# A change to a kernel

A Trainium2 kernel in raw Bass. Each change is traced through the code before it is run; then its result is given, and at the end why.

## The inputs

From the reference program:

~~~python
kernel_name = 'mk_seq_preln_d4_jaxref_r8_07a5ff'
~~~

The reference program's inputs, by name, type and shape:

~~~text
L0_attn_x: float32 [16, 256, 128]
L0_attn_Wqkv: float32 [384, 128]
L0_attn_Wproj: float32 [128, 128]
L0_attn_bproj: float32 [128]
L0_ffn_w_gate: int32 [384, 128]
L0_ffn_w_up: int32 [384, 128]
L0_ffn_w_down: int32 [128, 384]
L1_attn_Wqkv: float32 [128, 384]
L1_attn_bqkv: float32 [384]
L1_attn_Wout: float32 [128, 128]
L1_attn_bout: float32 [128]
L1_ffn_router_w: float32 [16, 128]
L1_ffn_correction_bias: float32 [16]
L1_ffn_gate_w: float32 [16, 128, 32]
L1_ffn_up_w: float32 [16, 128, 32]
L1_ffn_down_w: float32 [16, 32, 128]
L1_ffn_shared_gate_w: float32 [256, 128]
L1_ffn_shared_up_w: float32 [256, 128]
L1_ffn_shared_down_w: float32 [128, 256]
L2_attn_in_proj_w: float32 [128, 128]
L2_attn_conv_w: float32 [128, 1, 4]
L2_attn_conv_b: float32 [128]
L2_attn_W_q: float32 [128, 128]
L2_attn_W_k: float32 [128, 128]
L2_attn_W_v: float32 [128, 128]
L2_attn_W_alpha: float32 [128, 128]
L2_attn_b_alpha: float32 [128]
L2_attn_W_beta: float32 [128, 128]
L2_attn_b_beta: float32 [128]
L2_attn_out_proj_w: float32 [128, 128]
L2_ffn_W1: float32 [512, 128]
L2_ffn_b1: float32 [512]
L2_ffn_W2: float32 [128, 512]
L2_ffn_b2: float32 [128]
L3_attn_Wr: float32 [128, 2]
L3_attn_br: float32 [2]
L3_attn_step_bias: float32 [3]
L3_attn_ln1_g: float32 [128]
L3_attn_ln1_b: float32 [128]
L3_attn_ln2_g: float32 [128]
L3_attn_ln2_b: float32 [128]
L3_attn_ls1: float32 [128]
L3_attn_ls2: float32 [128]
L3_attn_Wqkv: float32 [128, 384]
L3_attn_Wout: float32 [128, 128]
L3_attn_Wgate: float32 [128, 128]
L3_attn_Win_ssm: float32 [128, 256]
L3_attn_conv_w: float32 [128, 1, 4]
L3_attn_conv_b: float32 [128]
L3_attn_Wout_ssm: float32 [128, 128]
L3_attn_Wg: float32 [128, 8]
L3_attn_W1: float32 [8, 128, 256]
L3_attn_W2: float32 [8, 256, 128]
L3_attn_W3: float32 [8, 128, 256]
L3_ffn_router_kernel_DE: float32 [128, 8]
L3_ffn_kernel_gating_EDF: float32 [8, 128, 256]
L3_ffn_kernel_up_EDF: float32 [8, 128, 256]
L3_ffn_kernel_down_EFD: float32 [8, 256, 128]
~~~

## The kernel

This version passes the check below. Parts that the changes do not touch are left out, as marked.

~~~python
from contextlib import ExitStack
import numpy as np
import concourse.bass as bass
from concourse import mybir
F32 = mybir.dt.float32
F32R = mybir.dt.float32r
BF16 = mybir.dt.bfloat16
I32 = mybir.dt.int32
ALU = mybir.AluOpType
ACT = mybir.ActivationFunctionType
AX = mybir.AxisListType
P = 128
BATCH, T, C = 16, 256, 128
TILES = BATCH * T // P
BLK = 512
NBLK = BATCH * T // BLK
# ... lines 17 to 37 left out
class Signal:
    def __init__(self, sem, per, base):
        self.sem, self.per, self.base = sem, per, base
    def at(self, it, k=None):
        return self.base + it * self.per + (self.per if k is None else k)
def begun(it):
    return not isinstance(it, int) or it > 0
def over(eng, n, body):
    body(0)
    with eng.Fori(1, n) as it:
        body(it)
def over_late(eng, n, body, late):
    body(0, lambda: None)
    with eng.Fori(1, n) as it:
        body(it, lambda: late(it - 1))
    late(n - 1)
class Kernel:
    def __init__(self, nc, ctx, dram):
# ... lines 56 to 59 left out
        self.ps = ctx.enter_context(nc.psum_tensor("ps", [P, 8, 512], F32))
        self.X = self.sb("X", [P, TILES, C])
        self.XT = self.sb("XT", [P, TILES * P])
# ... lines 63 to 65 left out
        self.scr2 = self.sb("scr2", [P, 9728])
# ... lines 67 to 70 left out
        at = 4096
        for name in ("l0", "l1a", "l1f"):
# ... lines 73 to 77 left out
        self.alloc_pack("l3m", self.scr2[:, 0:width["l3m"]])
# ... lines 79 to 81 left out
        self.stats = self.sb("stats", [P, 4, 6])
# ... lines 83 to 89 left out
        self.arrive = {n: self.sem("arrive_" + n) for n in
                       ("x", "const", "mask", "l0", "wint", "l1a", "l1f", "l2a", "l2f", "l3a", "l3m", "l3f")}
        self.stored = self.sem("stored")
        self.phase_end = self.sem("phase_end")
    def sb(self, name, shape, dt=F32):
        return self.ctx.enter_context(self.nc.sbuf_tensor(name, shape, dt))
    def sem(self, name):
        self.nsem += 1
        return self.ctx.enter_context(self.nc.semaphore(name))
    def signals(self, blocks, **per):
        found = {}
        for name, n in per.items():
            if name not in self.events:
                self.events[name] = [self.sem(name), 1 if name in PRIMED else 0]
            sem, base = self.events[name]
            found[name] = Signal(sem, n, base)
            self.events[name][1] = base + n * blocks
        return found
    def alloc_pack(self, name, ap):
        at, views = 0, {}
# ... lines 110 to 114 left out
    def carve(self, *shapes, base=None):
        out, at = [], 0
        base = self.scr if base is None else base
        for s in shapes:
            n = int(np.prod(s))
            v = base[:, at:at + n]
# ... lines 121 to 128 left out
        assert at <= base.shape[1], (at, base.shape)
        return out
    def step(self, pool):
        pool.tensor_tensor(self.neghalf[:, 62:63], self.neghalf[:, 60:61], self.neghalf[:, 61:62], ALU.add)
        pool.drain()
    def add_phase(self, **engines):
        self.phases.append(engines)
    def run(self, eng, name):
        for n, ph in enumerate(self.phases):
            if name in ph:
                ph[name](eng)
            if n < len(self.phases) - 1:
                eng.drain().then_inc(self.phase_end, 1)
                eng.wait_ge(self.phase_end, 5 * (n + 1))
def bc(ap, shape):
    return ap.broadcast_to(shape)
class Norm:
    def __init__(self, k, tiles, bank, router=None, tail_t=None, scale=None, shift=None, src=None):
        self.k, self.J, self.bank, self.router, self.tail_t = k, tiles, bank, router, tail_t
        self.scale, self.shift, self.src = scale, shift, src
        self.e = k.signals(TILES // tiles, var_ready=1, rstd_ready=1, xn_ready=1, turned=1, xt_ready=1,
                           **(dict(kept=1, logits_ready=1, logits_read=1) if router is not None else {}))
    def rows(self, it, j):
        return self.k.X[:, it * self.J + j, :] if self.src is None else self.src(it * self.J + j)
    def stats(self, dve, it):
        k, nc = self.k, self.k.nc
        for j in range(self.J):
            dve.bn_stats(k.stats[:, j, :], self.rows(it, j))
        dve.drain()
        for j in range(self.J):
            dve.bn_aggr(k.mv[:, j, :], k.stats[:, j, :])
        dve.drain()
        if begun(it):
            dve.wait_ge(self.e["rstd_ready"].sem, self.e["rstd_ready"].at(it - 1))
        dve.tensor_scalar_add(k.vare[:, 0:self.J], k.mv[:, 0:self.J, 1], LN_EPS).then_inc(self.e["var_ready"].sem, 1)
    def normalise(self, dve, it):
        k = self.k
        dve.wait_ge(self.e["rstd_ready"].sem, self.e["rstd_ready"].at(it))
        if begun(it):
            dve.wait_ge(self.e["turned"].sem, self.e["turned"].at(it - 1))
        for j in range(self.J):
            ins = dve.tensor_scalar(k.xn[:, j, :], self.rows(it, j), k.mv[:, j, 0:1], k.rstd[:, j:j + 1],
                                    ALU.subtract, ALU.mult)
        ins.then_inc(self.e["xn_ready"].sem, 1)
    def dve(self, dve, it):
        self.stats(dve, it)
        self.normalise(dve, it)
    def pool_rstd(self, pool, it):
        k = self.k
        pool.wait_ge(self.e["var_ready"].sem, self.e["var_ready"].at(it))
        if begun(it):
# ... lines 180 to 182 left out
    def pool_keep(self, pool, it):
        k = self.k
        pool.wait_ge(self.e["xt_ready"].sem, self.e["xt_ready"].at(it))
        k.step(pool)
        pool.tensor_copy(k.XT[:, bass.ts(it, self.J * P)], self.tail_t).then_inc(self.e["kept"].sem, 1)
    def pool(self, pool, it):
        self.pool_rstd(pool, it)
        if self.router is not None:
            self.pool_keep(pool, it)
    def pe(self, pe, it):
        k = self.k
        pe.wait_ge(self.e["xn_ready"].sem, self.e["xn_ready"].at(it))
        if begun(it):
            pe.wait_ge(self.e["xt_ready"].sem, self.e["xt_ready"].at(it - 1))
        for j in range(self.J):
            ins = pe.transpose(k.ps[:, self.bank, j * P:(j + 1) * P], k.xn[:, j, :], k.w["const"]["ident"])
        ins.then_inc(self.e["turned"].sem, 1)
    def pe_route(self, pe, it):
        k = self.k
        pe.wait_ge(self.e["xt_ready"].sem, self.e["xt_ready"].at(it))
        if begun(it):
# ... lines 204 to 209 left out
    def act(self, act, it):
        k = self.k
        act.wait_ge(self.e["turned"].sem, self.e["turned"].at(it))
        src = k.ps[:, self.bank, 0:self.J * P]
        if self.router is not None:
            if begun(it):
                act.wait_ge(self.e["kept"].sem, self.e["kept"].at(it - 1))
            if begun(it):
                act.wait_ge(self.e["logits_ready"].sem, self.e["logits_ready"].at(it - 1))
            dst = self.tail_t
        else:
            dst = k.XT[:, bass.ts(it, self.J * P)]
        if self.scale is None:
            act.activation(dst, src, ACT.Copy).then_inc(self.e["xt_ready"].sem, 1)
        else:
            act.activation(dst, src, ACT.Identity, bias=self.shift, scale=self.scale).then_inc(self.e["xt_ready"].sem, 1)
    def act_route(self, act, it):
        k = self.k
        n = self.router.shape[1]
        act.wait_ge(self.e["logits_ready"].sem, self.e["logits_ready"].at(it))
        for j in range(self.J):
            ins = act.activation(k.logits[:, it * self.J + j, 0:n], k.ps[:, self.bank, j * n:(j + 1) * n], ACT.Copy)
        ins.then_inc(self.e["logits_read"].sem, 1)
def phase_setup(k):
    nc = k.nc
    ln = Norm(k, 4, 0)
    def sp(sp):
        for name in ("const", "l0"):
            sp.dma_start(k.wload[name], k.dram[name]).then_inc(k.arrive[name], 16)
        sp.dma_start(k.X[:, :, :], k.dram["x"]).then_inc(k.arrive["x"], 16)
        sp.dma_start(k.wint, k.dram["wint"]).then_inc(k.arrive["wint"], 16)
        sp.dma_start(k.mpack[:, :], k.dram["mask"]).then_inc(k.arrive["mask"], 16)
        for name in ("l1a", "l1f", "l2a", "l2f", "l3a"):
            sp.dma_start(k.wload[name], k.dram[name]).then_inc(k.arrive[name], 16)
    def pool(pool):
        for name in PRIMED:
            pool.sem_inc(k.events[name][0], 1)
        pool.memset(k.neghalf[:, :], -0.5)
        pool.drain()
        over(pool, NBLK, lambda it: ln.pool(pool, it))
        pool.wait_ge(k.arrive["wint"], 16)
        pool.tensor_copy(k.wl0f, k.wint)
        pool.drain()
        pool.tensor_scalar(k.wl0f, k.wl0f, 1.0 / 127.0, None, ALU.mult)
        pool.drain()
    def dve(dve):
        dve.wait_ge(k.arrive["x"], 16)
        over(dve, NBLK, lambda it: ln.dve(dve, it))
        dve.wait_ge(k.arrive["const"], 16)
    def act(act):
        over(act, NBLK, lambda it: ln.act(act, it))
    def pe(pe):
        pe.wait_ge(k.arrive["const"], 16)
        over(pe, NBLK, lambda it: ln.pe(pe, it))
# ... lines 264 to 388 stand in the diff
    nc, ps = k.nc, k.ps
    outs = chunks // per_y
    routed_sig = dict(spread=routed, spread_read=routed) if routed else {}
    gated = b1 is None
    e = k.signals(NBLK, gu_ready=chunks, h_ready=chunks, down_done=chunks, y_read=outs, rows_done=1,
                  **(dict(act_ready=chunks) if gated else {}), **routed_sig)
    sil, hT, acc, hu, tmp = k.carve((2, 512), (2, 512), (4, 128), (512,), (4, 128))
    gate, up, down = w
    read, normed, turned, routes = (1, 4, 6, 8) if outs > 1 else (-1, 1, 2, 4)
    def pe(pe):
        if pre:
            pre(pe)
        def gu(it, c):
            if c >= 2:
                pe.wait_ge(e["h_ready"].sem, e["h_ready"].at(it, c - 1))
            else:
                if begun(it):
                    pe.wait_ge(e["h_ready"].sem, e["h_ready"].at(it - 1, chunks - 1 + c))
            if c < routed:
                if c:
                    pe.wait_ge(e["spread_read"].sem, e["spread_read"].at(it, c))
                else:
                    if begun(it):
                        pe.wait_ge(e["spread_read"].sem, e["spread_read"].at(it - 1))
            x = k.XT[:, bass.ts(it, BLK)]
            s = 2 * (c % 2)
            ins = pe.matmul(ps[:, s, :], gate[:, c * P:(c + 1) * P], x, start=True, stop=True)
            if gated:
                ins = pe.matmul(ps[:, s + 1, :], up[:, c * P:(c + 1) * P], x, start=True, stop=True)
            ins.then_inc(e["gu_ready"].sem, 1)
            if c < routed:
                pe.matmul(ps[:, 6, :], k.w["const"]["sel16"][0:16, c * P:(c + 1) * P],
                          comb_t[0:16, bass.ts(it, BLK)], start=True, stop=True).then_inc(e["spread"].sem, 1)
        def dn(it, c):
            y = c // per_y
            pe.wait_ge(e["h_ready"].sem, e["h_ready"].at(it, c + 1))
            if c % per_y == 0:
                if y >= 2:
                    pe.wait_ge(e["y_read"].sem, e["y_read"].at(it, y - 1))
                else:
                    if begun(it):
                        pe.wait_ge(e["y_read"].sem, e["y_read"].at(it - 1, outs - 1 + y if outs > 1 else 1))
            for j in range(4):
                ins = pe.matmul(ps[:, 4 + y % 2, j * P:(j + 1) * P], hT[:, c % 2, j * P:(j + 1) * P],
                                down[:, c * P:(c + 1) * P], start=(c % per_y == 0 and j == 0),
                                stop=(c % per_y == per_y - 1), skip_group_check=True)
            ins.then_inc(e["down_done"].sem, 1)
        def body(it, late):
            gu(it, 0)
            gu(it, 1)
            dn(it, 0)
            for c in range(2, chunks):
                gu(it, c)
                dn(it, c - 1)
                if c == turned:
                    late(0)
                if c == routes:
                    late(1)
            dn(it, chunks - 1)
        def late(it, stage):
            if ln and stage == 0:
                ln.pe(pe, it)
            if ln and stage == 1 and ln.router is not None:
                ln.pe_route(pe, it)
        over_staged(pe, NBLK, body, late, 2)
    def act(act):
        def one(it, c):
            act.wait_ge(e["gu_ready"].sem, e["gu_ready"].at(it, c + 1))
            if gated:
                if c >= 2:
                    act.wait_ge(e["h_ready"].sem, e["h_ready"].at(it, c - 1))
                else:
                    if begun(it):
                        act.wait_ge(e["h_ready"].sem, e["h_ready"].at(it - 1, chunks - 1 + c))
                act.activation(sil[:, c % 2, :], ps[:, 2 * (c % 2), :], func).then_inc(e["act_ready"].sem, 1)
            else:
                if c >= 2:
                    act.wait_ge(e["down_done"].sem, e["down_done"].at(it, c - 1))
                else:
                    if begun(it):
                        act.wait_ge(e["down_done"].sem, e["down_done"].at(it - 1, chunks - 1 + c))
                act.activation(hT[:, c % 2, :], ps[:, 2 * (c % 2), :], func, bias=b1[:, c:c + 1]).then_inc(e["h_ready"].sem, 1)
        def body(it, late):
            one(it, 0)
            one(it, 1)
            for c in range(2, chunks):
                one(it, c)
                if c == turned:
                    late(0)
                if c == routes:
                    late(1)
        def late(it, stage):
            if ln and stage == 0:
                ln.act(act, it)
            if ln and stage == 1 and ln.router is not None:
                ln.act_route(act, it)
        over_staged(act, NBLK, body, late, 2)
    def dve(dve):
# ... lines 487 to 497 left out
        def body(it, late):
            if read < 0:
                late(0)
            for c in range(chunks):
                if gated:
# ... lines 503 to 505 left out
                    else:
                        if begun(it):
# ... lines 508 to 520 left out
                if c == read:
                    late(0)
                if c == read + 1:
# ... lines 524 to 526 left out
        def late(it, stage):
            if stage == 0:
# ... lines 529 to 532 left out
                finish(dve, it, acc, tmp, e)
                dve.drain().then_inc(e["rows_done"].sem, 1)
            if stage == 1 and ln:
                ln.stats(dve, it)
            if stage == 2 and ln:
                ln.normalise(dve, it)
        if consts:
            consts.dve(dve)
        over_staged(dve, NBLK, body, late, 3)
    def pool(pool):
        if ln:
            over(pool, NBLK, lambda it: ln.pool(pool, it))
        if consts:
            consts.pool(pool)
    k.add_phase(pe=pe, act=act, dve=dve, pool=pool,
                **({"sp": store(e)} if store else {"sp": consts.sp} if consts else {}))
def tiles4(ap):
    return ap.rearrange("p (j c) -> p j c", c=P)
def row4(ap, n=4):
    return ap.rearrange("p (a c) -> p a c", a=1).broadcast_to([P, n, ap.shape[1]])
def pick_first_max(dve, v, code, work, picked):
    top, eq = work
    n, m = v.shape[1], v.shape[2]
    dve.tensor_reduce(top[:, 0:n], v, AX.X, ALU.max)
    dve.drain()
    dve.tensor_tensor(eq, v, spread_last(top[:, 0:n], m), ALU.is_equal)
    dve.drain()
    dve.tensor_tensor(eq, eq, row4(code, n), ALU.mult)
    dve.drain()
    dve.tensor_reduce(top[:, n:2 * n], eq, AX.X, ALU.max)
    dve.drain()
    dve.tensor_tensor(picked, eq, spread_last(top[:, n:2 * n], m), ALU.is_equal)
    dve.drain()
    dve.tensor_scalar(eq, picked, -BIG, None, ALU.mult)
    dve.drain()
    dve.tensor_tensor(v, v, eq, ALU.add)
    dve.drain()
def spread_last(ap, m):
    return ap.rearrange("p (n a) -> p n a", a=1).broadcast_to([P, ap.shape[1], m])
def phase_route_groups(k, comb_t):
    nc, ps, cst, w = k.nc, k.ps, k.w["const"], k.w["l1f"]
    e = k.signals(1, bounded=1, score_exp=1, combined=1)
    t = k.signals(NBLK, staged=1, comb_turned=1, comb_kept=1)
    expn, score, sb, eq, picked, sel, top, gs, g1, g2, geq, stage = k.carve(
        (32, 16), (32, 16), (32, 16), (32, 16), (32, 16), (32, 16), (256,), (32, 4), (32, 4), (32, 4), (32, 4), (4, 16))
    def act(act):
        act.wait_ge(e["bounded"].sem, e["bounded"].at(0))
        act.activation(expn, expn, ACT.Exp, scale=-1.0).then_inc(e["score_exp"].sem, 1)
        def body(it):
            act.wait_ge(t["comb_turned"].sem, t["comb_turned"].at(it))
            act.activation(comb_t[0:16, bass.ts(it, BLK)], ps[0:16, 0, :], ACT.Copy).then_inc(t["comb_kept"].sem, 1)
        over(act, NBLK, body)
    def pe(pe):
        pe.wait_ge(e["combined"].sem, e["combined"].at(0))
        def body(it):
            pe.wait_ge(t["staged"].sem, t["staged"].at(it))
            if begun(it):
                pe.wait_ge(t["comb_kept"].sem, t["comb_kept"].at(it - 1))
            for j in range(4):
                ins = pe.transpose(ps[0:16, 0, j * P:(j + 1) * P], stage[:, j, :], cst["ident"])
            ins.then_inc(t["comb_turned"].sem, 1)
        over(pe, NBLK, body)
    def pool(pool):
        pool.wait_ge(e["combined"].sem, e["combined"].at(0))
        def body(it):
            if begun(it):
                pool.wait_ge(t["comb_turned"].sem, t["comb_turned"].at(it - 1))
            k.step(pool)
            pool.tensor_copy(stage, k.combine[:, bass.ts(it, 4), :]).then_inc(t["staged"].sem, 1)
        over(pool, NBLK, body)
    def dve(dve):
        dve.wait_ge(k.arrive["l1f"], 16)
# ... lines 605 to 608 left out
        dve.reciprocal(score, expn)
# ... lines 610 to 612 left out
        four = lambda ap: ap.rearrange("p n (g m) -> p (n g) m", m=4)
# ... lines 614 to 645 left out
def phase_route_two(k, renormalise):
    cst = k.w["const"]
    e = k.signals(1, shifted=1, prob_exp=1)
    v, p, eq, picked, sel, top, pair = k.carve((32, 8), (32, 8), (32, 8), (32, 8), (32, 8), (128,), (2, 32))
# ... lines 650 to 652 left out
    def act(act):
        act.wait_ge(e["shifted"].sem, e["shifted"].at(0))
        act.activation(v, v, ACT.Exp).then_inc(e["prob_exp"].sem, 1)
        if soft:
            act.wait_ge(s["gap_ready"].sem, s["gap_ready"].at(0))
            act.activation(pair[:, 0, :], pair[:, 0, :], ACT.Exp).then_inc(s["gap_exp"].sem, 1)
# ... lines 659 to 705 left out
def over_staged(eng, n, body, late, stages):
    body(0, lambda stage: None)
    with eng.Fori(1, n) as it:
        body(it, lambda stage: late(it - 1, stage))
    for stage in range(stages):
        late(n - 1, stage)
# ... lines 712 to 716 left out
        (2, 4, 256), (2, 4, 256), (2, 4, 256), (2, 256), (2, 2, 4, 32), (2, 2, 128), base=k.scr_r))
class AttentionConstants:
# ... lines 719 to 721 left out
    def sp(self, sp):
        k, w, e = self.k, self.w, self.e
        wo, bqk = attention_buffers(k)[3], attention_buffers(k)[6]
        sp.wait_ge(k.arrive[self.name], 16)
        if self.biased:
            for n, src in enumerate(("bq", "bk")):
                for r in range(4):
                    for g in range(4):
                        at = 64 * (g // 2) + 16 * r + g % 2
                        sp.dma_start(bqk[at:at + 15:2, n:n + 1], w[src][32 * g:32 * g + 8, r:r + 1]).then_inc(
# ... lines 732 to 735 left out
    def pool(self, pool):
# ... lines 737 to 739 left out
        pool.wait_ge(k.arrive[self.name], 16)
# ... lines 741 to 745 left out
        for n, src in enumerate(("wq", "wk")):
            four = w[src].rearrange("p (r h g s d) -> p h r d g s", r=4, h=2, g=2, s=4)
# ... lines 748 to 761 left out
    def dve(self, dve):
# ... lines 763 to 766 left out
        dve.wait_ge(k.arrive["const"], 16)
# ... lines 768 to 778 left out
        if self.biased:
            dve.wait_ge(k.arrive[self.name], 16)
# ... lines 781 to 785 left out
    for it in range(n):
        body(it, (lambda stage: late(it - 1, stage)) if it else (lambda stage: None))
    for stage in range(stages):
        late(n - 1, stage)
def phase_attention(k, name, w, biased, causal, finish, ln):
    nc, ps, cst = k.nc, k.ps, k.w["const"]
# ... lines 792 to 795 left out
    PT, on, oT, tmp = k.carve((2, 4, 512), (2, 128), (256,), (2, 128), base=k.scr)
# ... lines 797 to 820 left out
    def pool(pool):
        def combined(c, half):
# ... lines 823 to 830 left out
            four = n.rearrange("p q (a c) -> p q a c", a=1).broadcast_to([P, 2, 4, 8])
# ... lines 832 to 843 left out
    def pe(pe):
        pe.wait_ge(k.arrive["mask"], 16)
        pe.wait_ge(k.arrive["l1f"], 16)
# ... lines 847 to 914 left out
        def turn_values(c):
# ... lines 916 to 922 left out
            ins.then_inc(e["o_turned"].sem, 1)
# ... lines 924 to 928 left out
        def project(c):
# ... lines 930 to 935 left out
            if has(c - 4):
                pe.wait_ge(ln.e["xt_ready"].sem, ln.e["xt_ready"].at(c - 4))
# ... lines 938 to 941 left out
        def turn_maxima(c, half):
            pe.wait_ge(e["comb_ready"].sem, e["comb_ready"].at(c, half + 1))
            if half:
                if has(c + 2):
                    pe.wait_ge(e["qk_split"].sem, e["qk_split"].at(c + 2))
                if has(c - 2):
                    pe.wait_ge(ln.e["xt_ready"].sem, ln.e["xt_ready"].at(c - 2))
                pe.wait_ge(e["v_kept"].sem, e["v_kept"].at(c))
            else:
                if has(c - 2):
                    pe.wait_ge(e["proj_read"].sem, e["proj_read"].at(c - 2))
# ... lines 953 to 962 left out
        def project_out(c):
# ... lines 964 to 966 left out
            ins.then_inc(e["proj_ready"].sem, 1)
        def project_values(c):
# ... lines 969 to 971 left out
            ins.then_inc(e["v_ready"].sem, 1)
        def route(c):
            pe.wait_ge(ln.e["xt_ready"].sem, ln.e["xt_ready"].at(c))
# ... lines 975 to 1011 left out
    def act(act):
        def exponentials(b, s):
# ... lines 1014 to 1019 left out
            act.activation(PT[:, g % 2, 2 * x:2 * x + 2, :], ps[:, 4:6, :],
                           ACT.Exp).then_inc(e["prob_ready"].sem, 1)
# ... lines 1022 to 1029 left out
        def keep_maxima(c, half):
            act.wait_ge(e["mt_turned"].sem, e["mt_turned"].at(c, half + 1))
            if half == 0:
                act.wait_ge(e["v_ready"].sem, e["v_ready"].at(c))
# ... lines 1034 to 1037 left out
            act.activation(mt[:, half, :], ps[:, 7, 0:256], ACT.Copy).then_inc(e["mt_kept"].sem, 1)
        def keep_values(c):
            act.wait_ge(e["v_ready"].sem, e["v_ready"].at(c))
# ... lines 1041 to 1046 left out
        def keep_sums(c):
            act.wait_ge(e["pv_done"].sem, e["pv_done"].at(c))
            if has(c - 1):
                act.wait_ge(e["o_turned"].sem, e["o_turned"].at(c - 1))
            act.activation(ob, ps[:, 6, :], ACT.Copy).then_inc(e["o_kept"].sem, 1)
        def keep_heads(c):
            act.wait_ge(e["heads_turned"].sem, e["heads_turned"].at(c))
            if has(c - 1):
                act.wait_ge(e["proj_ready"].sem, e["proj_ready"].at(c - 1))
# ... lines 1056 to 1060 left out
        def keep_logits(c):
            act.wait_ge(ln.e["logits_ready"].sem, ln.e["logits_ready"].at(c))
            n = ln.router.shape[1]
            act.activation(k.logits[:, 2 * c:2 * c + 2, 0:n], ps[:, 7, 256:256 + 2 * n].rearrange("p (j n) -> p j n", n=n),
                           ACT.Copy).then_inc(ln.e["logits_read"].sem, 1)
# ... lines 1066 to 1085 left out
    def dve(dve):
        def maxima(c, p):
# ... lines 1088 to 1091 left out
            blocks = 4 if causal else 2
# ... lines 1093 to 1108 left out
        def normalised(c):
            dve.wait_ge(e["o_turned"].sem, e["o_turned"].at(c))
# ... lines 1111 to 1121 left out
        for b, s in steps:
# ... lines 1123 to 1128 left out
            if s == 5 and has(b - 1):
                dve.wait_ge(e["proj_ready"].sem, e["proj_ready"].at(b - 1))
# ... lines 1131 to 1143 left out
def phase_delta_inputs(k, qkv, alpha, beta):
    nc, ps, w = k.nc, k.ps, k.w["l2a"]
# ... lines 1146 to 1149 left out
    def pe(pe):
        pe.wait_ge(k.arrive["l2a"], 16)
        def body(it, late):
            if begun(it):
                pe.wait_ge(e["conv_ready"].sem, e["conv_ready"].at(it - 1))
            pe.matmul(ps[:, 0, :], w["win"], k.XT[:, bass.ts(it, BLK)], start=True,
                      stop=True).then_inc(e["xp_ready"].sem, 1)
            late()
# ... lines 1158 to 1167 left out
    def act(act):
        def body(it, late):
            act.wait_ge(e["conv_ready"].sem, e["conv_ready"].at(it))
            act.activation(sg, c, ACT.Sigmoid).then_inc(e["conv_gate"].sem, 1)
            late()
        def late(it):
            act.wait_ge(e["five_ready"].sem, e["five_ready"].at(it))
            act.activation(sq, ps[:, 1:5, 0:256], ACT.Square).then_inc(e["squares"].sem, 1)
            act.wait_ge(e["gates_ready"].sem, e["gates_ready"].at(it))
            act.activation(gz, gz, ACT.Sigmoid).then_inc(e["gates_kept"].sem, 1)
        over_late(act, NBLK, body, late)
    def pool(pool):
        pool.memset(rn[:, :, 4:6], 1.0)
        pool.drain()
        def body(it):
            pool.wait_ge(e["norms_ready"].sem, e["norms_ready"].at(it))
            pool.tensor_tensor(rn[:, :, 0:4], n2, k.neghalf[:, 0:16].rearrange("p (a b) -> p a b", b=4), ALU.pow).then_inc(e["inverse_norms"].sem, 1)
        over(pool, NBLK, body)
    def dve(dve):
        dve.wait_ge(k.arrive["l2a"], 16)
        def body(it, late):
            dve.wait_ge(e["xp_ready"].sem, e["xp_ready"].at(it))
            conv_taps(dve, two(c), two(ps[:, 0, :]), w["cw"], w["cb"])
            dve.drain().then_inc(e["conv_ready"].sem, 1)
            late()
            dve.wait_ge(e["conv_gate"].sem, e["conv_gate"].at(it))
            dve.tensor_tensor(xc, c, sg, ALU.mult).then_inc(e["xc_ready"].sem, 1)
            dve.drain()
        def late(it):
# ... lines 1197 to 1199 left out
            dve.tensor_tensor(gz[:, 0], ps[:, 1:5, 384:512], row4(w["ba"]), ALU.add).then_inc(e["gates_ready"].sem, 1)
# ... lines 1201 to 1221 left out
def phase_decays(k, alpha, la, gam):
    ps, cst = k.ps, k.w["const"]
# ... lines 1224 to 1226 left out
    def act(act):
        act.wait_ge(e["clamped"].sem, e["clamped"].at(0))
        act.activation(la, alpha, ACT.Ln).then_inc(e["logs"].sem, 1)
        act.wait_ge(e["log_sums"].sem, e["log_sums"].at(0))
        act.activation(gam, ps[:, 0, 0:128].rearrange("p (a b) -> p a b", a=2), ACT.Exp)
    def pe(pe):
        pe.wait_ge(e["logs"].sem, e["logs"].at(0))
        flat = la.rearrange("p t h -> p (t h)")
        pe.matmul(ps[:, 0, 0:64], cst["upinc"], flat, start=True, stop=True)
        pe.matmul(ps[:, 0, 64:128], cst["gt"], flat, start=True, stop=True).then_inc(e["log_sums"].sem, 1)
    k.add_phase(dve=dve, act=act, pe=pe)
def phase_delta_rule(k, qkv, beta, la, gam):
    nc, ps, cst, w = k.nc, k.ps, k.w["const"], k.w["l2a"]
# ... lines 1240 to 1245 left out
    ln = Norm(k, 4, 7)
    slu, ratio, fade, kqo = k.carve((8, 128), (8, 128), (8, 128), (2, 2, 384))
    tri, Y0, XY, T1, XTm, levels, first, eye, U, S, R, oT, wkt, dim = k.carve(
        (2, 8, 256), (8, 64), (2, 2, 4, 64), (8, 64), (8, 128), (5, 64), (64,), (64,), (4, 128), (2, 128), (2, 128),
        (512,), (2, 128), (2, 128), base=k.scr2)
# ... lines 1251 to 1261 left out
    def tl(it):
        return slice(4 * it, 4 * it + 4)
# ... lines 1264 to 1271 left out
    def there(it):
        return 0 <= it < NBLK
    def wait(eng, name, it, n=None):
        if there(it):
            eng.wait_ge(e[name].sem, e[name].at(it, n))
    def pool(pool):
# ... lines 1278 to 1280 left out
        def window(it):
# ... lines 1282 to 1299 left out
            if there(a):
                wait(pool, "ratio_sum", a - 1)
                logs = la[:, tl(a), :].rearrange("p t h -> p (t h)")
                pool.tensor_tensor(slu, row4(cst["upinc"], 8), spread_last(logs, P), ALU.mult).then_inc(e["sums_ready"].sem, 1)
# ... lines 1304 to 1306 left out
        for it in range(-2, NBLK + 2):
            window(it)
    def pe(pe):
        pe.transpose(ps[:, 7, 0:P], cst["lvl"][:, 0:P], cst["ident"]).then_inc(masks[1], 1)
# ... lines 1311 to 1339 left out
        def small(out, left, right, start, pos, stop=False):
# ... lines 1341 to 1416 left out
        def state(v):
            wait(pe, "u0_kept", v)
            wait(pe, "wkt_ready", v)
            if there(v - 2):
                pe.wait_ge(ln.e["xt_ready"].sem, ln.e["xt_ready"].at(v - 2))
# ... lines 1422 to 1447 left out
        def project(v):
            wait(pe, "oT_kept", v)
            for t in range(4):
                ins = pe.matmul(ps[:, 6, t * P:(t + 1) * P], oT[:, t * P:(t + 1) * P], w["wout"], start=True, stop=True)
            ins.then_inc(e["out_ready"].sem, 1)
# ... lines 1453 to 1496 left out
        for it in range(-1, NBLK + 2):
            window(it)
    def act(act):
        def four(bank, n, rows):
            return ps[rows, bank, 256 * n:256 * n + 256].rearrange("p (n c) -> p n c", c=64)
# ... lines 1502 to 1513 left out
        def keep_corner(it, hf):
            wait(act, "corner_ready", it, hf + 1)
            act.activation(XTm[parts[0], units(hf), 64:128], four(2 * hf, 0, parts[0]),
                           ACT.Copy).then_inc(e["corner_kept"].sem, 1)
        def ratios(a, c):
            wait(act, "ratio_sum", a, c + 1)
            wait(act, "tri_kept", a - 1)
            act.activation(ratio[:, units(c)].rearrange("p u c -> p (u c)"), ps[:, 4 + c, :],
                           ACT.Exp).then_inc(e["ratio_exp"].sem, 1)
        def keep_qk(a, t):
# ... lines 1524 to 1529 left out
            act.activation(turned(a, t), ps[:, 4 + t % 2, 0:n], ACT.Copy).then_inc(e["qk_kept"].sem, 1)
        def keep_values(v, c):
            name = "u%d_" % c
            wait(act, name + "ready", v)
            if c == 0:
                wait(act, "o_ready", v - 1)
            act.activation(chunk(U, c), tiles4(ps[:, 6 + c, 0:256]), ACT.Copy).then_inc(e[name + "kept"].sem, 1)
        def keep_outputs(v):
            wait(act, "o_ready", v)
            wait(act, "out_ready", v - 1)
            act.activation(oT, ps[:, 6, :], ACT.Copy).then_inc(e["oT_kept"].sem, 1)
# ... lines 1541 to 1573 left out
        for it in range(-1, NBLK + 3):
            window(it)
    def dve(dve):
# ... lines 1577 to 1580 left out
            dve.tensor_copy(eye[parts[a], :], cst["ident"][parts[a], c])
# ... lines 1582 to 1611 left out
        def seeds(a):
# ... lines 1613 to 1618 left out
            dve.tensor_tensor(Y0, Y0, row4(eye, 8), ALU.add).then_inc(e["seed_ready"].sem, 1)
        def keep_state(v):
            wait(dve, "s_ready", v)
            wait(dve, "carry_ready", v - 1)
            dve.tensor_tensor(S, tiles4(ps[:, 7, 0:256]), row4(cst["bd64"], 2), ALU.mult).then_inc(e["s_kept"].sem, 1)
        def carried(v):
# ... lines 1625 to 1628 left out
            dve.tensor_tensor(R, chunk(qkv[:, tl(v), 256:384], 1), R, ALU.add).then_inc(e["rhs_ready"].sem, 1)
        def subtract_rows(v):
            wait(dve, "out_ready", v)
            xb = k.X[:, tl(v), :]
# ... lines 1633 to 1662 left out
        for it in range(-1, NBLK + 2):
            window(it)
    k.add_phase(pe=pe, act=act, dve=dve, pool=pool)
def phase_ternary(k, names):
    ps, cst, w = k.ps, k.w["const"], k.w["l2f"]
    e = k.signals(len(names), abs_rows=1, abs_sum=1)
    ones, part, s, t = k.carve((128,), (2,), (4,), (512,))
    magic = 1.5 * 2.0 ** 23
    def pe(pe):
        for n in range(len(names)):
            pe.wait_ge(e["abs_rows"].sem, e["abs_rows"].at(n))
            pe.matmul(ps[:, 0, 2 * n:2 * n + 1], ones, part[:, n:n + 1], start=True, stop=True).then_inc(e["abs_sum"].sem, 1)
    def dve(dve):
        dve.wait_ge(k.arrive["l2f"], 16)
# ... lines 1677 to 1697 left out
def phase_mix_inputs(k, xp, ssm, gate, wsum, rest):
    nc, ps, w, cst = k.nc, k.ps, k.w["l3a"], k.w["const"]
    e = k.signals(NBLK, xs_ready=1, xz_ready=1, nat_in=1, z_gate=1, g_gate=1, r_biased=1, r_kept=1,
                  conv_ready=1, conv_gate=1, ssm_in=1, ssm_out=1, ssm_read=1, gg_used=1)
    xs, c, sg, zg, u, gg, r, al, hl, tm = k.carve(
        (512,), (512,), (512,), (512,), (512,), (4, 128), (4, 4), (4, 1), (3, 4), (4, 4))
    def pool(pool):
        def body(it):
            if begun(it):
                pool.wait_ge(e["nat_in"].sem, e["nat_in"].at(it - 1))
            k.step(pool)
            pool.tensor_copy(xs, k.XT[:, bass.ts(it, BLK)]).then_inc(e["xs_ready"].sem, 1)
        over(pool, NBLK, body)
    def pe(pe):
        def body(it, late):
# ... lines 1713 to 1718 left out
            pe.wait_ge(e["xs_ready"].sem, e["xs_ready"].at(it))
# ... lines 1720 to 1724 left out
        def late(it):
            pe.wait_ge(e["ssm_in"].sem, e["ssm_in"].at(it))
            for j in range(4):
                ins = pe.matmul(ps[:, 4, j * P:(j + 1) * P], u[:, j * P:(j + 1) * P], w["wssm"], start=True, stop=True)
            ins.then_inc(e["ssm_out"].sem, 1)
        over_late(pe, NBLK, body, late)
    def act(act):
        def body(it):
# ... lines 1733 to 1737 left out
            act.activation(gg, tiles4(ps[:, 2, :]), ACT.Sigmoid).then_inc(e["g_gate"].sem, 1)
# ... lines 1739 to 1779 left out
        def late(it):
            dve.wait_ge(e["ssm_out"].sem, e["ssm_out"].at(it))
            for j in range(4):
                ins = dve.tensor_scalar(ssm[:, it * 4 + j, :], ps[:, 4, j * P:(j + 1) * P],
                                        rest[:, bass.ds(it * 4 + j, 1)], None, ALU.mult)
            ins.then_inc(e["ssm_read"].sem, 1)
        over_late(dve, NBLK, body, late)
    k.add_phase(pe=pe, act=act, pool=pool, dve=dve)
def eight_layers(nc, dram):
    with ExitStack() as ctx:
        k = Kernel(nc, ctx, dram)
        region = lambda at, n: k.region[:, at:at + n * TILES].rearrange("p (t c) -> p t c", t=TILES)
        X = k.X
        phase_setup(k)
        phase_linear_attention(k)
        def add_y(bias=None):
            def finish(dve, it, acc, tmp, e):
                y = tiles4(k.ps[:, 4, :])
                xb = X[:, bass.ts(it, 4), :]
# ... lines 1799 to 1809 left out
        def add_attention(dve, it, y, tmp, e):
            dve.tensor_tensor(tmp, y, row4(k.w["l1a"]["bout"], 2), ALU.add).then_inc(e["proj_read"].sem, 1)
            dve.drain()
            xb = X[:, bass.ts(it, 2), :]
# ... lines 1814 to 1832 left out
        def load_experts(sp):
            sp.dma_start(k.wload["l3m"], dram["l3m"]).then_inc(k.arrive["l3m"], 16)
# ... lines 1835 to 1839 left out
        def blend(dve, it, y, tmp, e):
            tl = bass.ts(it, 2)
            dve.tensor_tensor(tmp, y, gate[:, tl, :], ALU.mult).then_inc(e["proj_read"].sem, 1)
# ... lines 1843 to 1849 left out
        phase_attention(k, "l3a", w, False, False, blend,
                        Norm(k, 2, 7, router=w["wg"], tail_t=tail_t, scale=w["g2"], shift=w["be2"],
                             src=lambda t: xp[:, t, :]))
# ... lines 1853 to 1864 left out
        def experts_here(pe):
            pe.wait_ge(k.arrive["l3m"], 16)
            pe.wait_ge(k.arrive["l3f"], 16)
        def late_load(sp):
            sp.dma_start(k.wload["l3f"], dram["l3f"]).then_inc(k.arrive["l3f"], 16)
# ... lines 1870 to 1874 left out
        def last(dve, it, acc, tmp, e):
            xb = X[:, bass.ts(it, 4), :]
            dve.tensor_tensor(xb, xb, acc, ALU.add)
            dve.drain()
        def store(e):
            def sp(sp):
                def body(it):
                    sp.wait_ge(e["rows_done"].sem, e["rows_done"].at(it))
                    sp.dma_start(dram["out"][:, bass.ts(it, 4), :], X[:, bass.ts(it, 4), :]).then_inc(k.stored, 16)
# ... lines 1884 to 1903 left out
def phase_twice_normed(k, xp, consts):
    first = k.signals(NBLK, var1_ready=1, rstd1_ready=1)
    w = k.w["l3a"]
    ln = Norm(k, 4, 7, scale=w["g1"], shift=w["be1"], src=lambda t: xp[:, t, :])
    def dve(dve):
        def body(it):
# ... lines 1910 to 1923 left out
            xb = k.X[:, bass.ts(it, 4), :]
# ... lines 1925 to 1928 left out
    def pool(pool):
        def body(it):
            pool.wait_ge(first["var1_ready"].sem, first["var1_ready"].at(it))
            if begun(it):
                pool.wait_ge(ln.e["xn_ready"].sem, ln.e["xn_ready"].at(it - 1))
            pool.tensor_tensor(k.rstd[:, :], k.vare[:, :], k.neghalf[:, 0:4], ALU.pow).then_inc(first["rstd1_ready"].sem, 1)
            ln.pool(pool, it)
        over(pool, NBLK, body)
        consts.pool(pool)
    def act(act):
        act.wait_ge(k.arrive["l3a"], 16)
        over(act, NBLK, lambda it: ln.act(act, it))
    def pe(pe):
        over(pe, NBLK, lambda it: ln.pe(pe, it))
# ... lines 1943 to 1974 left out
def layout(x):
# ... lines 1976 to 1998 left out
    w["l3a"] = dict(wr=g(n + "Wr"), br=rows(g(n + "br")), sb=rows(g(n + "step_bias")),
# ... lines 2000 to 2002 left out
                    wq=heads_four(qkv[:, 0:128]), wk=heads_four(qkv[:, 128:256]), wv=qkv[:, 256:384],
# ... lines 2004 to 2029 left out
~~~

## The check

Each version is built for the chip and then run in the instruction-level simulator with its race detector on. The run must end, and the outputs must be finite and agree with the reference within bounds. A version can fail by a data race, a semaphore race, a deadlock, NaN or inf, wrong values, a read of memory that it has not written, or a refusal by the build. The simulator fills memory that was never written with NaN and refuses most reads of bytes that still belong to an earlier tile. The race detector takes semaphore waits and drains, with what follows from them, as order. Queue order serves between TensorE's matmuls and transposes, except in the row-tile case below; on another engine it does not order a compute instruction's write after an earlier compute instruction's read, whatever the distance. It also counts as data races, when nothing orders them, two engines on one PSUM bank and 32-partition quadrant, reads included; two matmuls from different row tiles of one tiling mode into one bank and quadrant; and two Pool instructions in which different Q7 cores both read or both write the same 16 partitions, the cores being counted from each operand's start partition. A wait on an engine's compute instruction covers its earlier compute instructions. Most reads of SBUF or PSUM bytes last written under another tensor's name are refused, padding included.

## Change 1, to the kernel above

~~~diff
--- before.py
+++ after.py
@@ -264,125 +264,156 @@
     k.add_phase(sp=sp, pool=pool, dve=dve, act=act, pe=pe)
 def phase_linear_attention(k):
     nc, ps, w, cst = k.nc, k.ps, k.w["l0"], k.w["const"]
-    e = k.signals(NBLK, xs_ready=1, q_ready=1, kv_ready=1, neg_ready=2, exp_ready=2, phi_ready=1, v_ready=1,
-                  prod_ready=1, bd_ready=1, out_ready=1, norm_ready=1, proj_ready=1, proj_read=1)
-    ln = Norm(k, 4, 7)
-    xs, qneg, kneg, phq, phk, vb, bd, ksb, rden, oT, tmp = k.carve(
-        (512,), (512,), (4, 128), (512,), (4, 128), (4, 129), (2, 128), (2, 128), (512,), (512,), (4, 128),
-        base=k.scr2)
-    def kpart(lo):
-        return ps[:, 1:3, :].rearrange("p b (t c) -> p b t c", c=256)[:, :, :, lo:lo + 128]
-    def four(ap):
-        return ap.rearrange("p (b t) c -> p b t c", b=2)
+    e = k.signals(NBLK, bias_added=1, q_ready=1, kv_ready=1, q_read=1, k_read=1, v_ready=1, phq_ready=1, phk_ready=1,
+                  prod_ready=1, bd_ready=1, out_ready=1, norm_ready=1, o_turned=1, oT_kept=1, proj_ready=1, proj_read=1)
+    ln = Norm(k, 4, 6)
+    eq, rq, ek, rk, phq, phk, vb, bd, den, o, oT = k.carve(
+        (512,), (512,), (512,), (512,), (2, 512), (4, 128), (4, 129), (2, 144), (4, 16), (4, 128), (512,), base=k.scr2)
+    heads16 = cst["bd8"].rearrange("p (h d) -> p h d", d=8)[:, :, 0]
+    def tl(it):
+        return slice(4 * it, 4 * it + 4)
+    def cols(it):
+        return slice(BLK * it, BLK * it + BLK)
+    def there(it):
+        return 0 <= it < NBLK
+    def wait(eng, name, it):
+        if there(it):
+            eng.wait_ge(e[name].sem, e[name].at(it))
     def pool(pool):
         pool.memset(vb[:, :, 128:129], 1.0)
-        def body(it, late):
-            if begun(it):
-                pool.wait_ge(e["kv_ready"].sem, e["kv_ready"].at(it - 1))
-            k.step(pool)
-            pool.tensor_copy(xs, k.XT[:, bass.ts(it, BLK)]).then_inc(e["xs_ready"].sem, 1)
-            late()
-        over_late(pool, NBLK, body, lambda it: ln.pool(pool, it))
+        pool.wait_ge(k.arrive["l0"], 16)
+        for it in range(NBLK):
+            pool.tensor_tensor(k.X[:, tl(it), :], k.X[:, tl(it), :], row4(w["bproj"]), ALU.add).then_inc(
+                e["bias_added"].sem, 1)
+        for it in range(NBLK):
+            ln.pool(pool, it)
     def pe(pe):
         pe.wait_ge(k.arrive["l0"], 16)
-        def body(it, late):
-            if begun(it):
-                pe.wait_ge(e["phi_ready"].sem, e["phi_ready"].at(it - 1))
-            pe.matmul(ps[:, 0, :], w["wq"], k.XT[:, bass.ts(it, BLK)], start=True, stop=True).then_inc(e["q_ready"].sem, 1)
-            pe.wait_ge(e["xs_ready"].sem, e["xs_ready"].at(it))
-            for j in range(4):
-                ins = pe.matmul(ps[:, 1 + j // 2, (j % 2) * 256:(j % 2) * 256 + 256], xs[:, j * P:(j + 1) * P],
-                                w["wkv"], start=True, stop=True)
-            ins.then_inc(e["kv_ready"].sem, 1)
-            late(0)
-            pe.wait_ge(e["phi_ready"].sem, e["phi_ready"].at(it))
-            pe.wait_ge(e["v_ready"].sem, e["v_ready"].at(it))
-            for b in range(2):
+        def sums(b):
+            wait(pe, "phk_ready", b)
+            wait(pe, "v_ready", b)
+            wait(pe, "bd_ready", b - 1)
+            for s in range(2):
                 for j in range(2):
-                    ins = pe.matmul(ps[:, 3, b * 256:b * 256 + 129], phk[:, 2 * b + j, :], vb[:, 2 * b + j, :],
+                    ins = pe.matmul(ps[:, 3, s * 256:s * 256 + 129], phk[:, 2 * s + j, :], vb[:, 2 * s + j, :],
                                     start=(j == 0), stop=(j == 1))
             ins.then_inc(e["prod_ready"].sem, 1)
-            late(1)
-            late(2)
-        def late(it, stage):
-            if stage == 0:
-                pe.wait_ge(e["bd_ready"].sem, e["bd_ready"].at(it))
-                for b in range(2):
-                    pe.matmul(ps[:, 4, b * 256:(b + 1) * 256], bd[:, b, :], phq[:, b * 256:(b + 1) * 256],
-                              start=True, stop=True)
-                    ins = pe.matmul(ps[:, 5, b * 256:(b + 1) * 256], ksb[:, b, :], phq[:, b * 256:(b + 1) * 256],
-                                    start=True, stop=True)
-                ins.then_inc(e["out_ready"].sem, 1)
-            if stage == 1:
-                pe.wait_ge(e["norm_ready"].sem, e["norm_ready"].at(it))
-                if begun(it):
-                    pe.wait_ge(e["proj_read"].sem, e["proj_read"].at(it - 1))
-                for j in range(4):
-                    ins = pe.matmul(ps[:, 6, j * P:(j + 1) * P], oT[:, j * P:(j + 1) * P], w["wproj"], start=True, stop=True)
-                ins.then_inc(e["proj_ready"].sem, 1)
-            if stage == 2:
-                ln.pe(pe, it)
-        over_staged(pe, NBLK, body, late, 3)
+        def queries(a):
+            wait(pe, "q_read", a - 1)
+            pe.matmul(ps[:, 0, :], w["wq"], k.XT[:, cols(a)], start=True, stop=True).then_inc(e["q_ready"].sem, 1)
+        def keys_values(a):
+            wait(pe, "v_ready", a - 1)
+            for j in range(4):
+                ins = pe.matmul(ps[:, 1 + j // 2, (j % 2) * 256:(j % 2) * 256 + 256],
+                                k.XT[:, BLK * a + j * P:BLK * a + j * P + P], w["wkv"], start=True, stop=True)
+            ins.then_inc(e["kv_ready"].sem, 1)
+        def uses(b):
+            wait(pe, "bd_ready", b)
+            wait(pe, "phq_ready", b)
+            wait(pe, "norm_ready", b - 1)
+            for j in range(4):
+                ins = pe.matmul(ps[:, 4 + j // 2, (j % 2) * 256:(j % 2) * 256 + 144], phq[:, b % 2, j * P:(j + 1) * P],
+                                bd[:, j // 2, :], start=True, stop=True)
+            ins.then_inc(e["out_ready"].sem, 1)
+        def turn(c):
+            wait(pe, "norm_ready", c)
+            if there(c - 2):
+                pe.wait_ge(ln.e["xt_ready"].sem, ln.e["xt_ready"].at(c - 2))
+            for j in range(4):
+                ins = pe.transpose(ps[:, 6, j * P:(j + 1) * P], o[:, j, :], cst["ident"])
+            ins.then_inc(e["o_turned"].sem, 1)
+        def project(c):
+            wait(pe, "oT_kept", c)
+            wait(pe, "proj_read", c - 1)
+            for j in range(4):
+                ins = pe.matmul(ps[:, 7, j * P:(j + 1) * P], oT[:, j * P:(j + 1) * P], w["wproj"], start=True, stop=True)
+            ins.then_inc(e["proj_ready"].sem, 1)
+        for it in range(NBLK + 3):
+            if there(it - 1):
+                sums(it - 1)
+            if there(it):
+                queries(it)
+            if there(it - 2):
+                turn(it - 2)
+            if there(it):
+                keys_values(it)
+            if there(it - 1):
+                uses(it - 1)
+            if there(it - 2):
+                project(it - 2)
+            if there(it - 3):
+                ln.pe(pe, it - 3)
     def act(act):
-        def body(it, late):
-            for n, t in enumerate((qneg, kneg)):
-                act.wait_ge(e["neg_ready"].sem, e["neg_ready"].at(it, n + 1))
-                act.activation(t, t, ACT.Exp).then_inc(e["exp_ready"].sem, 1)
-            act.wait_ge(e["kv_ready"].sem, e["kv_ready"].at(it))
-            act.wait_ge(e["phi_ready"].sem, e["phi_ready"].at(it))
-            if begun(it):
-                act.wait_ge(e["prod_ready"].sem, e["prod_ready"].at(it - 1))
-            act.activation(vb[:, :, 0:128].rearrange("p (b t) c -> p b t c", b=2), kpart(128),
-                           ACT.Copy).then_inc(e["v_ready"].sem, 1)
-            late()
-        over_late(act, NBLK, body, lambda it: ln.act(act, it))
+        def feature(a, exp, pos, src, ready, read, after):
+            wait(act, ready, a)
+            wait(act, after, a - 1)
+            act.activation(exp, src, ACT.Exp)
+            act.activation(pos, src, ACT.Relu).then_inc(e[read].sem, 1)
+        def kpart(lo):
+            return ps[:, 1:3, :].rearrange("p b (t c) -> p b t c", c=256)[:, :, :, lo:lo + 128]
+        for it in range(NBLK + 3):
+            if there(it):
+                feature(it, eq, rq, ps[:, 0, :], "q_ready", "q_read", "phq_ready")
+            if there(it - 2):
+                wait(act, "o_turned", it - 2)
+                wait(act, "proj_ready", it - 3)
+                act.activation(oT, ps[:, 6, :], ACT.Copy).then_inc(e["oT_kept"].sem, 1)
+            if there(it):
+                four = lambda ap: ap.rearrange("p (b t c) -> p b t c", b=2, t=2)
+                feature(it, four(ek), four(rk), kpart(0), "kv_ready", "k_read", "phk_ready")
+                wait(act, "prod_ready", it - 1)
+                act.activation(vb[:, :, 0:128].rearrange("p (b t) c -> p b t c", b=2), kpart(128),
+                               ACT.Copy).then_inc(e["v_ready"].sem, 1)
+            if there(it - 3):
+                ln.act(act, it - 3)
     def dve(dve):
         dve.wait_ge(k.arrive["l0"], 16)
-        def body(it, late):
-            dve.wait_ge(e["q_ready"].sem, e["q_ready"].at(it))
-            dve.tensor_scalar_min(qneg, ps[:, 0, :], 0.0).then_inc(e["neg_ready"].sem, 1)
-            dve.wait_ge(e["kv_ready"].sem, e["kv_ready"].at(it))
-            dve.tensor_scalar_min(four(kneg), kpart(0), 0.0).then_inc(e["neg_ready"].sem, 1)
-            late(0)
-            dve.wait_ge(e["exp_ready"].sem, e["exp_ready"].at(it, 1))
-            if begun(it):
-                dve.wait_ge(e["out_ready"].sem, e["out_ready"].at(it - 1))
-            dve.scalar_tensor_tensor(phq, ps[:, 0, :], 0.0, qneg, ALU.max, ALU.add)
-            dve.wait_ge(e["exp_ready"].sem, e["exp_ready"].at(it, 2))
-            for b in range(2):
-                ins = dve.scalar_tensor_tensor(phk[:, 2 * b:2 * b + 2, :], kpart(0)[:, b], 0.0,
-                                               kneg[:, 2 * b:2 * b + 2, :], ALU.max, ALU.add)
-            ins.then_inc(e["phi_ready"].sem, 1)
-            late(1)
-            dve.wait_ge(e["prod_ready"].sem, e["prod_ready"].at(it))
-            for b in range(2):
-                dve.tensor_tensor(bd[:, b, :], ps[:, 3, b * 256:b * 256 + 128], cst["bd8"], ALU.mult)
-                ins = dve.tensor_scalar(ksb[:, b, :], cst["bd8"], ps[:, 3, b * 256 + 128:b * 256 + 129], None, ALU.mult)
-            ins.then_inc(e["bd_ready"].sem, 1)
-            late(2)
-        def late(it, stage):
-            if stage == 0:
-                dve.wait_ge(e["out_ready"].sem, e["out_ready"].at(it))
-                dve.tensor_scalar_add(rden, ps[:, 5, :], 1e-6)
-                dve.drain()
-                dve.reciprocal(rden, rden)
-                dve.drain()
-                if begun(it):
-                    dve.wait_ge(e["proj_ready"].sem, e["proj_ready"].at(it - 1))
-                dve.tensor_tensor(oT, ps[:, 4, :], rden, ALU.mult).then_inc(e["norm_ready"].sem, 1)
-            if stage == 1:
-                dve.wait_ge(e["proj_ready"].sem, e["proj_ready"].at(it))
-                dve.tensor_tensor(tmp, ps[:, 6, :].rearrange("p (j c) -> p j c", c=P),
-                                  w["bproj"].rearrange("p (a c) -> p a c", a=1).broadcast_to([P, 4, P]),
-                                  ALU.add).then_inc(e["proj_read"].sem, 1)
-                dve.drain()
-                xb = k.X[:, bass.ts(it, 4), :]
-                dve.tensor_tensor(xb, xb, tmp, ALU.add)
-                dve.drain()
-                ln.stats(dve, it)
-            if stage == 2:
-                ln.normalise(dve, it)
-        over_staged(dve, NBLK, body, late, 3)
+        def features(a):
+            wait(dve, "q_read", a)
+            wait(dve, "out_ready", a - 2)
+            dve.scalar_tensor_tensor(phq[:, a % 2], eq, 1.0, rq, ALU.min, ALU.add).then_inc(e["phq_ready"].sem, 1)
+            wait(dve, "k_read", a)
+            wait(dve, "prod_ready", a - 1)
+            dve.scalar_tensor_tensor(phk.rearrange("p t c -> p (t c)"), ek, 1.0, rk, ALU.min,
+                                     ALU.add).then_inc(e["phk_ready"].sem, 1)
+        def blocks(b):
+            wait(dve, "prod_ready", b)
+            wait(dve, "out_ready", b - 1)
+            both = ps[:, 3, :].rearrange("p (s c) -> p s c", s=2)
+            dve.tensor_tensor(bd[:, :, 0:128], both[:, :, 0:128], row4(cst["bd8"], 2), ALU.mult)
+            sums = both[:, :, 128:129].broadcast_to([P, 2, 16])
+            mask = heads16.rearrange("p (a h) -> p a h", a=1).broadcast_to([P, 2, 16])
+            dve.tensor_tensor(bd[:, :, 128:144], sums, mask, ALU.mult).then_inc(e["bd_ready"].sem, 1)
+        def divide(c):
+            wait(dve, "out_ready", c)
+            out = ps[:, 4:6, :].rearrange("p b c -> p (b c)").rearrange("p (j c) -> p j c", c=256)
+            dve.tensor_scalar_add(den, out[:, :, 128:144], 1e-6)
+            dve.drain()
+            dve.reciprocal(den, den)
+            dve.drain()
+            wait(dve, "o_turned", c - 1)
+            part = den.rearrange("p j (h a) -> p j h a", a=1).broadcast_to([P, 4, 16, 8])
+            dve.tensor_tensor(o.rearrange("p j (h d) -> p j h d", d=8),
+                              out[:, :, 0:128].rearrange("p j (h d) -> p j h d", d=8), part,
+                              ALU.mult).then_inc(e["norm_ready"].sem, 1)
+        def add_rows(c):
+            wait(dve, "proj_ready", c)
+            wait(dve, "bias_added", c)
+            xb = k.X[:, tl(c), :]
+            dve.tensor_tensor(xb, xb, tiles4(ps[:, 7, :]), ALU.add)
+            dve.drain().then_inc(e["proj_read"].sem, 1)
+        for it in range(NBLK + 3):
+            if there(it - 2):
+                divide(it - 2)
+            if there(it - 1):
+                blocks(it - 1)
+            if there(it - 3):
+                ln.normalise(dve, it - 3)
+            if there(it):
+                features(it)
+            if there(it - 2):
+                add_rows(it - 2)
+                ln.stats(dve, it - 2)
     k.add_phase(pool=pool, pe=pe, act=act, dve=dve)
 def phase_ffn(k, w, chunks, per_y, func=ACT.Silu, b1=None, comb_t=None, routed=0, comb=None, finish=None, ln=None,
               pre=None, store=None, consts=None):
~~~

### Trace

1. The hunks in diff order. There is one hunk, inside `phase_linear_attention`.
   - Signals: `xs_ready`, `neg_ready`, `exp_ready` and `phi_ready` go. `bias_added`, `q_read`, `k_read`, `phq_ready`, `phk_ready`, `o_turned` and `oT_kept` come.
   - `ln` moves from bank 7 to bank 6.
   - Carve from `scr2`: `eq, rq, ek, rk, phq, phk, vb, bd, den, o, oT`.
   - Pool: memset of `vb` column 128, then eight bias adds into `k.X`, then the `ln` loop. The `xs` copies go.
   - PE: static windows over banks 0 (q), 1-2 (kv), 3 (sums), 4-5 (uses), 6 (turn and `ln`), 7 (project).
   - ACT: Exp and Relu straight from PSUM, the `oT` copy, the `vb` copy.
   - DVE: `features`, `blocks`, `divide`, `add_rows`, and `ln` in two parts.

2. Space. The carve takes 4*512 + 1024 + 512 + 516 + 288 + 64 + 512 + 512 = 5476 floats, against 9728 in `scr2`. The old carve took 5124. The assert holds.

3. Bank 6, shared by `turn` and `ln.pe`. Can a transpose overwrite data that ACT has not read? `turn(c)` is in window c+2, and the last `ln.pe` before it is `ln.pe(c-2)`. The line `pe.wait_ge(ln.e["xt_ready"].sem, ln.e["xt_ready"].at(c - 2))` covers that read. In the other direction, `ln.pe(c-1)` follows `project(c)`, which waits `oT_kept` at c. With c=2 in window 4: `xt_ready` 0, `turn(2)`, `oT_kept` 2, `project(2)`, `ln.pe(1)`. Both directions are ordered.

4. Other banks.
   - Bank 0: `queries(a)` waits `q_read` a-1, carried by the Relu, and the earlier Exp is covered.
   - Banks 1-2: `keys_values(a)` waits `v_ready` a-1, the last ACT read in program order.
   - Bank 3: `sums(b)` waits `bd_ready` b-1, carried by the second DVE read.
   - Banks 4-5: `uses(b)` waits `norm_ready` b-1.
   - Bank 7: `project(c)` waits `proj_read` c-1, placed on a drain after the read.
   Each bank has one PE writer and one reader engine in any window. In bank 3 the two column halves are finished one after the other, so the second `start` clears only bits of a closed group, which the Trainium skill's PSUM page says leaves data untouched.

5. SBUF rewrites.
   - `eq`/`rq`: ACT waits `phq_ready` a-1. `ek`/`rk`: it waits `phk_ready` a-1.
   - `phq[:, a % 2]`: DVE waits `out_ready` a-2. `phk`: DVE waits `prod_ready` a-1.
   - `bd`: DVE waits `out_ready` b-1.
   - `o`: DVE waits `o_turned` c-1. `oT`: ACT waits `proj_ready` c-1.
   - `den`: the multiply reads it at c and `tensor_scalar_add` rewrites it at c+1. The drain in `add_rows(c)` lies between.
   - `k.mv`: `normalise(it-3)` reads it and `ln.stats(it-2)` rewrites it. The same drain lies between.

6. `k.X`. Pool adds the bias and DVE adds the projection later. `add_rows(c)` has `wait(dve, "bias_added", c)`, so each block is ordered. Pool itself waits `arrive["l0"]` before reading `bproj`.

7. Removed waits and what they covered. In the old code, Pool ran the memset of `vb[:, :, 128:129]` and then the `xs` copy with `xs_ready`. The old PE had `pe.wait_ge(e["xs_ready"].sem, ...)` before the `phk`/`vb` matmul. A wait on an engine's compute instruction covers its earlier compute instructions, so that wait also ordered the memset. The new code drops `xs_ready`. Does anything replace it before the first `sums`?

8. The first `sums` by hand. PE in window 0 runs `queries(0)` and `keys_values(0)`. In window 1 it runs `sums(0)`:
   - `wait(pe, "phk_ready", 0)`: DVE, from `features(0)`, which waits `q_read` and `k_read` (ACT). `out_ready` -2 and `prod_ready` -1 are skipped by `there`. DVE's earlier wait is `arrive["l0"]`, a DMA of the setup phase.
   - `wait(pe, "v_ready", 0)`: ACT, which waits `q_ready` and `kv_ready` (PE). `prod_ready` -1 is skipped.
   - `wait(pe, "bd_ready", -1)`: skipped.
   The matmul then reads `vb[:, 2 * s + j, :]`, which is 129 columns, including column 128.
   No link in these chains comes from a Pool instruction of this phase. The phase barrier precedes the memset, so it does not order it before the read.

9. Is there any other Pool edge? Pool's increments in this phase are `bias_added` and the Norm's. The first waiter on `bias_added` is `add_rows(0)`, in DVE window 2. The waiters on `rstd_ready` are `stats(1)` in window 3 (its `begun(0)` is false) and `normalise(0)` in window 3. `sums(0)` comes before all of these in the dependency order, because `add_rows(0)` needs `proj_ready` 0, which needs `out_ready` 0, which needs `prod_ready` 0. So the memset and the read in `sums(0)` have no order. ACT's `vb` copy writes only columns 0 to 127 and does not touch these bytes.

10. Would timing hide it? The memset is a short instruction at the head of Pool's stream, so the value is probably there when PE reads it. The detector, however, goes by semaphore waits and drains, and none joins the two. The write by Pool and the read by PE on the same bytes are unordered on every schedule.

11. Deadlock check. Middle window 4: PE `sums(3)` needs `phk_ready` 3 and `v_ready` 3 from window 3. DVE `divide(2)` needs `out_ready` 2 from window 3. `blocks(3)` needs `prod_ready` 3. `features(4)` needs q and k, for which PE must pass `turn(2)`, and its `norm_ready` 2 was given by `divide(2)`. `uses(3)` needs `bd_ready` 3, given before `features`. `add_rows(2)` needs `project(2)`, whose `oT_kept` 2 follows ACT's copy. Last window 10: `normalise(7)`, `ln.pe(7)` and `ln.act(7)` follow in a chain with Pool's `rstd`. No cycle appears.

12. Operands. `blocks` and `divide` take one PSUM input and one SBUF input each. Matmul widths of 129, 144, 256 and 512 fit a bank at their offsets (256+144=400). Pool touches no PSUM. The arithmetic min(exp x, 1) + relu x equals the old exp(min(x,0)) + max(x,0), and `heads16` takes one column per head of `bd8`, so values agree. The contents of `PRIMED` are left out.

13. Weighing. Banks, buffer reuse, waits and values all close except one place: Pool's memset of the ones column of `vb` lost the semaphore that ordered it before PE's read in `sums(0)`. That is certain on every schedule and is met in the second PE window. The forecast is a data race between Pool's write and PE's read of `vb[:, :, 128:129]`.

Verdict before the run: it fails with a data race (chance of passing: 5 in 100).

### Result

The version failed with a data race.

~~~text
RaceCondition: Single-core race (core 0)
READ(scr2) without proper synchronization with prior op WRITE(scr2) which is Pool instruction #18, but this READ is only synchronized with Pool instructions through #17.
Prior Instruction I-20564 :  PL Memset wait:S[phase_end]>=5 out=[dt.float32@scr2_set+3712:[[9728, 128], [129, 4]]] mode=Const constant=1065353216 
Current Instruction I-819 :  PE Matmult wait:S[v_ready]>=1 out=[dt.float32@ps_set+1536:[[4096, 128], [1, 129]]] in=[dt.float32@scr2_set+3584:[[9728, 128], [1, 129]], dt.float32@scr2_set+3072:[[9728, 128], [1, 128]]] start_tensor_calc=True stop_tensor_calc=False tile_size=(128, 128) tile_position=(0, 0) 
~~~

## Trying a fix

Steps 7 to 9 found it: the prior op, Pool #18, is the memset at `scr2_set+3712`, column 128 of `vb`; the current one is `sums(0)` on PE, waiting `v_ready` 1 from ACT. Issued by DVE, the memset is covered by `phk_ready`, which PE already waits for.

~~~diff
--- before.py
+++ after.py
@@ -281,5 +281,4 @@
             eng.wait_ge(e[name].sem, e[name].at(it))
     def pool(pool):
-        pool.memset(vb[:, :, 128:129], 1.0)
         pool.wait_ge(k.arrive["l0"], 16)
         for it in range(NBLK):
@@ -369,4 +368,5 @@
     def dve(dve):
         dve.wait_ge(k.arrive["l0"], 16)
+        dve.memset(vb[:, :, 128:129], 1.0)
         def features(a):
             wait(dve, "q_read", a)
~~~

The DVE memset precedes `features(0)`, so the wait for `phk_ready` 0 in `sums(0)` covers it, and later sums follow in PE order. ACT writes only columns 0 to 127, so no second writer meets those bytes. No count, space or wait changes. The remaining risk is a fault behind the first race, in left-out lines or in later windows that the failed run did not reach. Chance of passing: 88 in 100.

The patched version passed the check.

The run confirms that the memset, placed ahead of `features(0)` on DVE, is ordered before the read, and that no second fault shows in the simulator; the patched version was not run on a chip. The patch cures the fault without a new semaphore or wait. It gives up only the memset's independence from DVE's `arrive["l0"]` wait and its place on Pool. The similar `pool.memset(rn[:, :, 4:6], 1.0)` needs no mending if its readers on other engines, in lines left out, wait for `inverse_norms`, which follows it on Pool; the kernel before the change passed the check with it.

## Why change 1 failed

The deciding rule is the check's: between engines, only waits and drains, with what follows from them, give order. Before the change Pool ran the same memset and then the `xs` copy carrying `xs_ready`, and PE's `pe.wait_ge(e["xs_ready"].sem, ...)` covered both. The Trainium skill's architecture page calls unsynchronized concurrent access a real hazard, so a chip could read a stale ones column; timing would likely hide it (not run).

The trace in hindsight. The cause reached is the reported one, and steps 7 to 9 decided it. Recounted and holding: the carve of 5476 against 5124 before, the second 144-wide `uses` output of a bank ending at column 400, the eight bias adds, the last window 10, and `stats(1)` and `normalise(0)` as the first waiters on `rstd_ready`, in window 3. In step 9 the bracket is misplaced: the false `begun(0)` belongs to `stats(0)`, and `stats(1)` does wait; nothing rests on it. Step 10's "probably there" is a guess about timing. Step 12 notes that `PRIMED` is left out, and nothing rests on it. No second fault was named; the patched version keeps the bank, reuse and wait structure of steps 3 to 6 and 11, so its pass supports them in the simulator only.

To carry over. When a change deletes a copy together with its semaphore, list every earlier instruction of that engine, one-time memsets included, that the deleted wait also ordered. For each one whose bytes another engine still reads or writes, find an edge that remains before the first such access, or add one.
